# A change to a kernel

A Trainium2 kernel in Tile for eight cores. Each change is traced through the code before it is run; then its result is given, and at the end why.

## The inputs

From the reference program:

~~~python
kernel_name = 'mk_prb_d1_jaxref_r4_ac90a2'
_drawn_inputs = setup_float32
def setup_float32(seed: int=0):
    np.random.seed(seed)
    _w = jnp.asarray
    def _L0_attn_setup():
        import jax, jax.numpy as jnp
        import numpy as np
        EMBED_DIM = 256
        NUM_HEADS = 16
        HEAD_DIM = EMBED_DIM // NUM_HEADS
        B, T = (2, 512)
        key = jax.random.key(0)
        ks = jax.random.split(key, 7)
        s = 0.02
        return {'x': jax.random.normal(ks[0], (B, T, EMBED_DIM), dtype=jnp.float32), 'Wq': jax.random.normal(ks[1], (EMBED_DIM, EMBED_DIM), dtype=jnp.float32) * s, 'bq': jax.random.normal(ks[2], (EMBED_DIM,), dtype=jnp.float32) * s, 'Wkv': jax.random.normal(ks[3], (2 * HEAD_DIM, EMBED_DIM), dtype=jnp.float32) * s, 'bkv': jax.random.normal(ks[4], (2 * HEAD_DIM,), dtype=jnp.float32) * s, 'Wo': jax.random.normal(ks[5], (EMBED_DIM, EMBED_DIM), dtype=jnp.float32) * s, 'bo': jax.random.normal(ks[6], (EMBED_DIM,), dtype=jnp.float32) * s}
    _L0_attn_in = _L0_attn_setup()
    def _L0_ffn_setup():
        import jax, jax.numpy as jnp
        import numpy as np
        from jax import lax
        TOP_K = 1
        key = jax.random.key(0)
        ks = jax.random.split(key, 9)
        B, N, C = (4, 512, 256)
        E, L, R = (6, 100, 16)
        return {'feats': jax.random.normal(ks[0], (B, N, C), jnp.float32), 'A': jax.random.normal(ks[1], (E, L, R), jnp.float32) * 0.05, 'B': jax.random.normal(ks[2], (E, R, C), jnp.float32) * 0.05, 'w_gate': jax.random.normal(ks[3], (C, E), jnp.float32) * 0.02, 'wt_w': jax.random.normal(ks[4], (C, C), jnp.float32) * (1.0 / np.sqrt(C)), 'wt_b': jax.random.normal(ks[5], (C,), jnp.float32) * 0.01, 'wd_w': jax.random.normal(ks[6], (C, C), jnp.float32) * (1.0 / np.sqrt(C)), 'wd_b': jax.random.normal(ks[7], (C,), jnp.float32) * 0.01, 'scale': jnp.full((1,), 0.001, jnp.float32)}
    _L0_ffn_in = _L0_ffn_setup()
    _d = {'L0_attn_x': _L0_attn_in['x'], 'L0_attn_Wq': _L0_attn_in['Wq'], 'L0_attn_bq': _L0_attn_in['bq'], 'L0_attn_Wkv': _L0_attn_in['Wkv'], 'L0_attn_bkv': _L0_attn_in['bkv'], 'L0_attn_Wo': _L0_attn_in['Wo'], 'L0_attn_bo': _L0_attn_in['bo'], 'L0_ffn_A': _L0_ffn_in['A'], 'L0_ffn_B': _L0_ffn_in['B'], 'L0_ffn_w_gate': _L0_ffn_in['w_gate'], 'L0_ffn_wt_w': _L0_ffn_in['wt_w'], 'L0_ffn_wt_b': _L0_ffn_in['wt_b'], 'L0_ffn_wd_w': _L0_ffn_in['wd_w'], 'L0_ffn_wd_b': _L0_ffn_in['wd_b'], 'L0_ffn_scale': _L0_ffn_in['scale']}
    _x0 = _d['L0_attn_x']
    _d['L0_attn_x'] = jax.random.normal(jax.random.fold_in(jax.random.key(0), 1), (16, 512, 256), dtype=_x0.dtype)
    del _x0
    return _d
def setup_float32(seed=0):
    import zlib
    import numpy as np
    out = dict(_drawn_inputs(seed))
    spreads = {}
    factors = {'L0_attn_Wq': 8.0,
     'L0_attn_bq': 8.0,
     'L0_attn_Wkv': 8.0,
     'L0_attn_bkv': 8.0,
     'L0_attn_Wo': 8.0,
     'L0_attn_bo': 5.436,
     'L0_ffn_A': 8.0,
     'L0_ffn_B': 8.0,
     'L0_ffn_w_gate': 8.0,
     'L0_ffn_wt_w': 8.0,
     'L0_ffn_wt_b': 8.0,
     'L0_ffn_wd_w': 8.0,
     'L0_ffn_wd_b': 8.0}
    for name, (base, spread) in spreads.items():
        noise = np.random.default_rng([zlib.crc32(name.encode()), seed]).standard_normal(out[name].shape)
        drawn = base * np.exp(spread * noise) if base else spread * noise
        out[name] = jnp.asarray(drawn.astype(out[name].dtype))
    for name, factor in factors.items():
        out[name] = (out[name] * factor).astype(out[name].dtype)
    return out
def setup_inputs():
    return {k: jnp.asarray(v).astype(jnp.bfloat16) for k, v in setup_float32(0).items()}
~~~

## The kernel

This version passes the check below.

~~~python
from contextlib import ExitStack
from concourse import bass, mybir
from concourse.masks import make_identity
from concourse.kernels.custom_comms.mesh import tile_mesh_allgather_device
from concourse.libnrt import PhysicalAddress, get_dma_mask_from_physical, logical_to_physical_core_id
BF = mybir.dt.bfloat16
F32 = mybir.dt.float32
ALU = mybir.AluOpType
ACTF = mybir.ActivationFunctionType
AX = mybir.AxisListType
SHIFT = 60.0
BIG = float(2**19)
Z_LO, Z_HI = 1e-35, 1e30
LOG_TINY = -103.97208
LOG_EPS = -15.942385
COLS_PER_SLOT = 500.0
def input_shard_spec():
    return {"L0_attn_x": (("core_a", "core_b", "hbm"), None, None)}
def kernel(tc, ins, outs):
    nc = tc.nc
    out = outs[0]
    x = ins["L0_attn_x"]
    with (
        tc.sbuf_pool(name="const", bufs=1) as cp,
        tc.sbuf_pool(name="work", bufs=2) as wp,
        tc.psum_pool(name="psa", bufs=1) as psa,
        tc.psum_pool(name="psb", bufs=1) as psb,
        tc.psum_pool(name="po", bufs=1) as po,
        tc.psum_pool(name="pm", bufs=2) as pm,
        tc.manual_schedule(),
        ExitStack() as stack,
    ):
        every = cp.tile([128, 7, 8, 256], BF, name="every")
        outsb = cp.tile([128, 8, 256], BF, name="outsb")
        xb = [cp.tile([128, 4, 256], BF, name=f"xb{b}") for b in range(2)]
        xv = [x[b].rearrange("(a h t) c -> h a t c", h=4, t=4) for b in range(2)]
        def load(eng, name, shape, src):
            t = cp.tile(shape, BF, name=name)
            eng.dma_start(t[:], src)
            return t
        nc.sync.dma_start(xb[0][:, 0:2], xv[0][:, :, 0:2])
        nc.scalar.dma_start(xb[0][:, 2:4], xv[0][:, :, 2:4])
        kp_ = lambda n: ins[n].rearrange("(k p) e -> p k e", p=128)
        row = lambda ap, n: ap.rearrange("(o c) -> o c", o=1).broadcast_to([n, ap.shape[0]])
        wq = load(nc.sync, "wq", [128, 2, 256], kp_("L0_attn_Wq"))
        wkv = load(nc.scalar, "wkv", [32, 256], ins["L0_attn_Wkv"][:, :])
        nc.scalar.preload_act_table_set("natural_log_exp_and_others")
        braw = cp.tile([32, 4, 16], BF, name="braw")
        nc.sync.dma_start(braw[0:4], ins["L0_attn_bq"].rearrange("(h t d) -> t h d", t=4, d=16))
        nc.sync.dma_start(braw[4:5], ins["L0_attn_bkv"][0:16].rearrange("(o p d) -> p o d", o=1, p=1)
                          .broadcast_to([1, 4, 16]))
        bvb = load(nc.sync, "bvb", [128, 16], row(ins["L0_attn_bkv"][16:32], 128))
        At = load(nc.sync, "At", [100, 6, 16], ins["L0_ffn_A"].rearrange("e l r -> l e r"))
        Bt = load(nc.sync, "Bt", [96, 256], ins["L0_ffn_B"].rearrange("e r c -> (e r) c"))
        wt = load(nc.sync, "wt", [128, 2, 256], kp_("L0_ffn_wt_w"))
        wd = load(nc.sync, "wd", [128, 2, 256], kp_("L0_ffn_wd_w"))
        wo = load(nc.sync, "wo", [128, 2, 256], kp_("L0_attn_Wo"))
        scl = load(nc.sync, "scl", [128, 1], row(ins["L0_ffn_scale"], 128))
        wtb = load(nc.sync, "wtb", [128, 2], ins["L0_ffn_wt_b"].rearrange("(k p) -> p k", p=128))
        wdb = load(nc.sync, "wdb", [1, 256], row(ins["L0_ffn_wd_b"], 1))
        bob = load(nc.sync, "bob", [128, 256], row(ins["L0_attn_bo"], 128))
        nc.sync.dma_start(xb[1][:], xv[1])
        wg = load(nc.sync, "wg", [128, 2, 6], kp_("L0_ffn_w_gate"))
        wz = cp.tile([128, 512], BF, name="wz")
        nc.vector.memset(wz[:], 0.0)
        load_cols = [0.0]
        def free(ap):
            n = 1
            for d in ap.shape[1:]:
                n *= d
            return n
        def mm(o, lhsT, rhs, **kw):
            load_cols[0] += free(rhs) * lhsT.shape[0] / 128 * (0.25 if o.shape[0] == 32 else 1.0)
            nc.tensor.matmul(o, lhsT, rhs, **kw)
        def tr(o, i, idn):
            load_cols[0] += i.shape[0] * i.shape[0] / 128
            nc.tensor.transpose(o, i, idn)
        def keep_warm(o, n):
            for _ in range(n):
                mm(o, wz[:, 0:128], wz[:], start=True, stop=True)
        ident = cp.tile([128, 128], BF, name="ident")
        make_identity(nc, ident[:])
        epsb = cp.tile([128, 1], F32, name="epsb")
        nc.vector.memset(epsb[:], 1e-5)
        wqT = cp.tile([128, 2, 4, 4, 32], BF, name="wqT")
        nc.vector.memset(wqT[:], 0.0)
        wkT = cp.tile([128, 2, 4, 32], BF, name="wkT")
        nc.vector.memset(wkT[:], 0.0)
        bpad = cp.tile([32, 4, 32], BF, name="bpad")
        nc.gpsimd.memset(bpad[:], 0.0)
        nc.gpsimd.memset(bpad[:, :, 16:17], 1.0)
        nc.gpsimd.memset(bpad[0:4, :, 16:17], -4.0 * SHIFT)
        wvT = cp.tile([128, 2, 16], BF, name="wvT")
        VA = cp.tile([128, 2, 4, 17], BF, name="vaug")
        vaug = [VA[:, b] for b in range(2)]
        nc.vector.memset(VA[:], 1.0)
        nc.gpsimd.tensor_copy(bpad[0:5, :, 0:16], braw[0:5])
        bmask = cp.tile([96, 6], BF, name="bmask")
        nc.gpsimd.memset(bmask[:], 1.0)
        nc.gpsimd.affine_select(out=bmask[:], in_=bmask[:], compare_op=ALU.is_ge, fill=0.0, base=0,
                                pattern=[[-16, 6]], channel_multiplier=1)
        nc.gpsimd.affine_select(out=bmask[:], in_=bmask[:], compare_op=ALU.is_ge, fill=0.0, base=15,
                                pattern=[[16, 6]], channel_multiplier=-1)
        AI = cp.tile([128, 6, 100], BF, name="AI")
        nc.gpsimd.memset(AI[96:128], 1.0)
        nc.gpsimd.affine_select(out=AI[96:128], in_=AI[96:128], compare_op=ALU.is_equal, fill=0.0, base=0,
                                pattern=[[-1, 6], [0, 100]], channel_multiplier=1)
        nc.gpsimd.affine_select(out=AI[96:128], in_=AI[96:128], compare_op=ALU.not_equal, fill=1.0, base=-6,
                                pattern=[[0, 6], [0, 100]], channel_multiplier=1)
        nzm = cp.tile([120, 5], BF, name="nzm")
        nc.gpsimd.memset(nzm[:], 1.0)
        for e in range(6):
            nc.gpsimd.affine_select(out=nzm[:], in_=nzm[:], compare_op=ALU.not_equal, fill=0.0, base=-100 * e,
                                    pattern=[[120, 5]], channel_multiplier=1)
        GA = cp.tile([120, 5, 104], BF, name="GA")
        nc.gpsimd.memset(GA[:], 1.0)
        BW1 = cp.tile([128, 2, 104], BF, name="BW1")
        nc.gpsimd.memset(BW1[:], 0.0)
        e102 = cp.tile([1, 104], BF, name="e102")
        nc.gpsimd.memset(e102[:], 0.0)
        nc.gpsimd.memset(e102[:, 102:103], 1.0)
        ZT = cp.tile([128, 2, 512], BF, name="zT")
        zT = [ZT[:, b] for b in range(2)]
        ewt = cp.tile([128, 4, 6], F32, name="ewt")
        for e in range(6):
            nc.gpsimd.memset(ewt[:, :, e:e + 1], float(6 - e))
        mbs = cp.tile([128, 4, 8], BF, name="mbs")
        nc.gpsimd.memset(mbs[:], 0.0)
        def mt(shape, dt=F32):
            return pm.tile(shape, dt, name="m", tag="m")
        xn = [cp.tile([128, 4, 256], BF, name=f"xn{b}") for b in range(2)]
        XNT = cp.tile([128, 2, 2, 4, 128], BF, name="xnT")
        xnT = [XNT[:, b] for b in range(2)]
        lnst = [cp.tile([128, 4, 6], F32, name=f"lnst{b}") for b in range(2)]
        lnmv = [cp.tile([128, 4, 2], F32, name=f"lnmv{b}") for b in range(2)]
        lnr = [cp.tile([128, 2, 4], F32, name=f"lnr{b}") for b in range(2)]
        def ln_stats(b, t):
            nc.vector.bn_stats(lnst[b][:, t, :], xb[b][:, t, :])
            nc.vector.bn_aggr(lnmv[b][:, t, :], lnst[b][:, t, :])
        lnsq = cp.tile([128, 2], F32, name="lnsq")
        lnjk = cp.tile([128, 2, 256], BF, name="lnjk")
        def ln_stats_act(b, t):
            nc.scalar.activation(lnjk[:, 0], xb[b][:, t, :], ACTF.Copy, scale=1.0 / 256, accum_out=lnsq[:, 0:1])
            nc.scalar.activation(lnjk[:, 1], xb[b][:, t, :], ACTF.Square, scale=1.0 / 16, accum_out=lnsq[:, 1:2])
        def ln_stats_act2(b, t):
            nc.vector.tensor_copy(lnmv[b][:, t, 0:1], lnsq[:, 0:1])
            nc.vector.scalar_tensor_tensor(lnmv[b][:, t, 1:2], lnsq[:, 0:1], lnsq[:, 0:1], lnsq[:, 1:2],
                                           ALU.mult, ALU.subtract, reverse1=True)
        def ln_rstd(b, t0, t1):
            nc.scalar.activation(lnr[b][:, 0, t0:t1], lnmv[b][:, t0:t1, 1], ACTF.Ln, bias=epsb[:])
            nc.scalar.activation(lnr[b][:, 1, t0:t1], lnr[b][:, 0, t0:t1], ACTF.Exp, scale=-0.5)
        def ln_norm(b, t):
            nc.vector.tensor_scalar(xn[b][:, t, :], xb[b][:, t, :], lnmv[b][:, t, 0:1], lnr[b][:, 1, t:t + 1],
                                    ALU.subtract, ALU.mult)
        def ln_T(b, h, copy):
            tp = mt([128, 2, 2, 128], BF)
            for t in range(2):
                for k in range(2):
                    tr(tp[:, k, t, :], xn[b][:, 2 * h + t, k * 128:(k + 1) * 128], ident[:])
            copy(xnT[b][:, :, 2 * h:2 * h + 2, :], tp[:])
        bqT = cp.tile([128, 4], F32, name="bqT")
        bkT = cp.tile([128, 1], F32, name="bkT")
        tqk = {}
        def prep_q_mm():
            tq = tqk[0] = psa.tile([128, 2, 256], BF, name="tq", tag="sa")
            for k in range(2):
                for o in range(2):
                    tr(tq[:, k, o * 128:(o + 1) * 128], wq[:, o, k * 128:(k + 1) * 128], ident[:])
        def prep_q_ev():
            for k in range(2):
                nc.scalar.activation(wqT[:, k, :, :, 0:16],
                                     tqk[0][:, k].rearrange("p (h t d) -> p t h d", t=4, d=16), ACTF.Copy, scale=0.25)
        def prep_kv_mm():
            tk = tqk[1] = psb.tile([128, 2, 32], BF, name="tk", tag="sb")
            for k in range(2):
                tr(tk[:, k, :], wkv[:, k * 128:(k + 1) * 128], ident[0:32, 0:32])
        def prep_kv_ev():
            tk = tqk[1]
            nc.vector.tensor_copy(wkT[:, :, :, 0:16],
                                  tk[:, :, 0:16].rearrange("p k (o d) -> p k o d", o=1).broadcast_to([128, 2, 4, 16]))
            nc.vector.tensor_copy(wvT[:], tk[:, :, 16:32])
        def prep_b():
            tb = psa.tile([128, 32], BF, name="tb", tag="sa")
            tr(tb[:], bpad[:].rearrange("p j d -> p (j d)"), ident[0:32, 0:32])
            nc.vector.tensor_scalar(bqT[:], tb[:, 0:4], 0.25, None, ALU.mult)
            nc.vector.tensor_copy(bkT[:], tb[:, 4:5])
        woT = cp.tile([128, 2, 256], BF, name="woT")
        wdTs = cp.tile([128, 2, 256], BF, name="wdTs")
        wtT = cp.tile([128, 2, 256], BF, name="wtT")
        sclf = cp.tile([128, 1], F32, name="sclf")
        def prep_T(dst, src, scale=None):
            t = mt([128, 2, 256], BF)
            for k in range(2):
                for o in range(2):
                    tr(t[:, k, o * 128:(o + 1) * 128], src[:, o, k * 128:(k + 1) * 128], ident[:])
            if scale is None:
                nc.vector.tensor_copy(dst[:], t[:])
            else:
                nc.vector.tensor_scalar(dst[:], t[:], scale, None, ALU.mult)
        AT = cp.tile([96, 100], BF, name="AT")
        BT = cp.tile([128, 2, 96], BF, name="BT")
        BW = cp.tile([104, 256], BF, name="BW")
        wdbs = cp.tile([1, 256], BF, name="wdbs")
        def prep_A():
            ta = mt([96, 100], BF)
            tr(ta[:], At[:].rearrange("l e r -> l (e r)"), ident[0:100, 0:100])
            nc.vector.tensor_copy(AT[:], ta[:])
            nc.gpsimd.tensor_tensor(AI[0:96], AT[:].rearrange("p (o l) -> p o l", o=1).broadcast_to([96, 6, 100]),
                                    bmask[:].rearrange("p (e o) -> p e o", o=1).broadcast_to([96, 6, 100]), ALU.mult)
        def prep_GA():
            tg = mt([120, 5, 102], BF)
            for i in range(5):
                tr(tg[:, i, :], AI[0:102].rearrange("p e l -> p (e l)")[:, i * 120:(i + 1) * 120],
                                    ident[0:102, 0:102])
            nc.vector.tensor_tensor(GA[:, :, 0:102], tg[:],
                                    nzm[:].rearrange("p (i o) -> p i o", o=1).broadcast_to([120, 5, 102]), ALU.mult)
        def prep_B():
            tb = mt([128, 2, 96], BF)
            for k in range(2):
                tr(tb[:, k, :], Bt[:, k * 128:(k + 1) * 128], ident[0:96, 0:96])
            nc.vector.tensor_copy(BT[:], tb[:])
        def prep_BW1():
            t = mt([128, 2, 96])
            for d in range(2):
                for c in range(2):
                    mm(t[:, d, :], wtT[:, c, d * 128:(d + 1) * 128], BT[:, c, :],
                                     start=c == 0, stop=c == 1)
            nc.vector.tensor_copy(BW1[:, :, 0:96], t[:])
        def prep_wtb():
            nc.gpsimd.tensor_copy(BW1[:, :, 96:102],
                                  wtb[:].rearrange("p (k o) -> p k o", o=1).broadcast_to([128, 2, 6]))
        def prep_BW():
            t = mt([104, 256])
            for d in range(2):
                mm(t[:], BW1[:, d, :], wdTs[:, d, :], start=d == 0, stop=False)
            mm(t[:], e102[:], wdbs[:], start=False, stop=True)
            nc.vector.tensor_copy(BW[:], t[:])
        KT = cp.tile([128, 2, 4, 128], BF, name="kT")
        kT = [KT[:, b] for b in range(2)]
        def kproj(b, h, act):
            kp = mt([128, 2, 128])
            for k in range(2):
                mm(kp[:].rearrange("p a s -> p (a s)"), wkT[:, k].rearrange("p j d -> p (j d)"),
                                 xnT[b][:, k, 2 * h:2 * h + 2].rearrange("p a s -> p (a s)"), start=k == 0, stop=k == 1)
            if act:
                nc.scalar.activation(kT[b][:, 2 * h:2 * h + 2], kp[:], ACTF.Identity, bias=bkT[:])
            else:
                nc.vector.tensor_scalar(kT[b][:, 2 * h:2 * h + 2], kp[:], bkT[:], None, ALU.add)
        def vproj(b):
            vps = mt([128, 4, 16])
            for c in range(4):
                for k in range(2):
                    mm(vps[:, c, :], xnT[b][:, k, c, :], wvT[:, k, :], start=k == 0, stop=k == 1)
            nc.vector.tensor_tensor(vaug[b][:, :, 0:16], vps[:],
                                    bvb[:].rearrange("p (o d) -> p o d", o=1).broadcast_to([128, 4, 16]), ALU.add)
        qst = {}
        qps = {}
        def qproj(b, tau):
            qp = qps[b, tau] = mt([128, 512])
            qs = qst[b, tau] = wp.tile([128, 512], BF, name="qs")
            for k in range(2):
                mm(qp[:], wqT[:, k, tau].rearrange("p h d -> p (h d)"),
                   xnT[b][:, k].rearrange("p t (h a) -> p a h t", h=4), start=k == 0, stop=k == 1)
            nc.vector.tensor_scalar(qs[:], qp[:], bqT[:, tau:tau + 1], None, ALU.add)
        def qproj_halves(b, tau):
            qs = qst[b, tau] = wp.tile([128, 512], BF, name="qs")
            qv = qs[:].rearrange("p (a h t) -> p t h a", h=4, t=4)
            for i in range(2):
                qp = psb.tile([128, 256], F32, name="qh", tag="sb") if i == 0 else mt([128, 256])
                for k in range(2):
                    mm(qp[:], wqT[:, k, tau].rearrange("p h d -> p (h d)"),
                       xnT[b][:, k, 2 * i:2 * i + 2].rearrange("p t s -> p (t s)"), start=k == 0, stop=k == 1)
                src = qp[:].rearrange("p (t h a) -> p t h a", t=2, h=4)
                if i == 0:
                    nc.scalar.activation(qv[:, 0:2], src, ACTF.Identity, bias=bqT[:, tau:tau + 1])
                else:
                    nc.vector.tensor_scalar(qv[:, 2:4], src, bqT[:, tau:tau + 1], None, ALU.add)
        RING = 20
        ring = cp.tile([128, 16, RING, 32], BF, name="ring")
        rzc = cp.tile([128, 140], F32, name="rzc")
        rzall = rzc[:, 0:128].rearrange("p (b t h) -> p b t h", b=2, t=4)
        rzf = rzc[:, 128:140]
        r1 = cp.tile([128, 8, 256], F32, name="r1")
        gb = cp.tile([128, 6, 256], F32, name="gb")
        FUSED = ((1, 2), (1, 3))
        obs, ons, chs = {}, {}, {}
        budget = [0.0]
        wu = po.tile([128, 512], F32, name="wu", tag="o")
        def fill(cols):
            budget[0] = max(budget[0] + cols - load_cols[0], -128.0)
            load_cols[0] = 0.0
            while budget[0] >= 120 and junk:
                mm(junk[-1][:, 272:512], wz[:, 0:128], wz[:, 0:240], start=False, stop=True, skip_group_check=True)
                budget[0] -= 240
                load_cols[0] = 0.0
        junk = [wu]
        def scores(unit, wide):
            pool, tag, n = (psa, "sa", 3) if wide else (psb, "sb", 2)
            s = pool.tile([128, n, 512], F32, name=tag, tag=tag)
            for i, (b, tau, c, hq) in enumerate(unit):
                mm(s[:, i, :], kT[b][32 * hq:32 * hq + 32, c, :], qst[b, tau][32 * hq:32 * hq + 32, :],
                   start=True, stop=True)
            m = len(unit)
            b, tau, c, hq = unit[0]
            r = (64 * b + 16 * tau + 4 * c + hq) % RING
            assert r + m <= RING
            nc.scalar.activation(ring[:, :, r:r + m, :].rearrange("p h s a -> p s h a"),
                                 s[:, 0:m].rearrange("p s (h a) -> p s h a", a=32), ACTF.Exp)
        def pv(b, tau, c, h):
            first = c == 0 and h == 0
            if first:
                obt = po.tile([128, 512], F32, name="ob", tag="o")
                junk.append(obt)
                obs[b, tau] = obt[:, 0:272].rearrange("p (h d) -> p h d", d=17)
            r = (64 * b + 16 * tau + 4 * c) % RING
            mm(obs[b, tau][:, h, :], ring[:, h, r:r + 4, :].rearrange("p s a -> p (s a)"), vaug[b][:, c, :],
               start=first, stop=c == 3, skip_group_check=True)
        def norm(b, tau):
            ob = obs[b, tau]
            rz = rzall[:, b, tau, :]
            nc.vector.reciprocal(rz, ob[:, :, 16])
            on = wp.tile([128, 16, 16], BF, name="on")
            nc.vector.tensor_tensor(on[:], ob[:, :, 0:16],
                                    rz.rearrange("p (h o) -> p h o", o=1).broadcast_to([128, 16, 16]), ALU.mult)
            ons[b, tau] = on
        def chainT(b, tau):
            on = ons[b, tau]
            tp = mt([128, 2, 128], BF)
            for k in range(2):
                tr(tp[:, k, :], on[:].rearrange("p h d -> p (h d)")[:, k * 128:(k + 1) * 128], ident[:])
            oT = wp.tile([128, 2, 128], BF, name="oT")
            nc.vector.tensor_copy(oT[:], tp[:])
            chs[b, tau] = oT
        def chainO(b, tau, last=None):
            oT = chs[b, tau]
            ap_ = mt([128, 512])
            for k in range(2):
                mm(ap_[:, 0:256], oT[:, k, :], woT[:, k, :], start=k == 0, stop=k == 1)
            dst = outsb if ((b, tau) in FUSED if last is None else last) else r1
            nc.vector.tensor_tensor(dst[:, b * 4 + tau, :], ap_[:, 0:256], r1[:, b * 4 + tau, :], ALU.add)
        def resid(b, t):
            i8 = b * 4 + t
            nc.gpsimd.tensor_tensor(r1[:, i8, :], xb[b][:, t, :], xn[b][:, t, :], ALU.add)
            nc.gpsimd.tensor_tensor(r1[:, i8, :], r1[:, i8, :], bob[:], ALU.add)
        def fin(i8):
            nc.gpsimd.tensor_tensor(outsb[:, i8, :], r1[:, i8, :], gb[:, i8, :], ALU.add)
        pf = [cp.tile([120, 5, 4, 128], BF, name=f"pf{b}") for b in range(2)]
        GT = [cp.tile([104, 4, 128], BF, name=f"GT{b}") for b in range(2)]
        bc6 = lambda ap: ap.rearrange("p (t o) -> p t o", o=1).broadcast_to([128, 4, 6])
        def ffn_zT(b):
            z = mt([96, 512])
            for k in range(2):
                mm(z[:], BT[:, k, :], xnT[b][:, k].rearrange("p a s -> p (a s)"),
                                 start=k == 0, stop=k == 1)
            nc.vector.tensor_copy(zT[b][0:96, :], z[:])
        def ffn_gate1(b):
            gl = mt([128, 4, 6])
            for t in range(4):
                for k in range(2):
                    mm(gl[:, t, :], xnT[b][:, k, t, :], wg[:, k, :], start=k == 0, stop=k == 1)
            m1 = wp.tile([128, 4], F32, name="m1")
            nc.vector.tensor_reduce(m1[:], gl[:], AX.X, ALU.max)
            eq = wp.tile([128, 4, 6], F32, name="eq")
            nc.vector.tensor_tensor(eq[:], gl[:], bc6(m1[:]), ALU.is_ge)
            nc.vector.tensor_tensor(eq[:], eq[:], ewt[:], ALU.mult)
            m2 = wp.tile([128, 4], F32, name="m2")
            nc.vector.tensor_reduce(m2[:], eq[:], AX.X, ALU.max)
            nc.vector.tensor_tensor(eq[:], eq[:], bc6(m2[:]), ALU.is_equal)
            nc.vector.tensor_scalar(mbs[:, :, 0:6], eq[:], 1.0, BIG, ALU.subtract, ALU.mult)
        def ffn_gate2(b):
            mtp = mt([8, 4, 128], BF)
            for t in range(4):
                tr(mtp[:, t, :], mbs[:, t, :], ident[:])
            nc.vector.tensor_copy(zT[b][96:104, :], mtp[:].rearrange("p t s -> p (t s)"))
        AIf = AI[0:103].rearrange("p e l -> p (e l)")
        def ffn_scores(b, part, rows=102):
            i0, n, pool, tag = ((0, 3, psa, "sa"), (3, 2, psb, "sb"))[part]
            s = pool.tile([128, n, 512], F32, name=tag, tag=tag)
            for ii in range(n):
                i = i0 + ii
                mm(s[0:120, ii, :], AIf[0:rows, i * 120:(i + 1) * 120], zT[b][0:rows, :],
                                 start=True, stop=True)
            nc.scalar.activation(pf[b][:, i0:i0 + n], s[0:120, 0:n, :].rearrange("p i (a s) -> p i a s", a=4),
                                 ACTF.Exp, scale=1.0 / 16.0)
            budget[0] += COLS_PER_SLOT * n
        gns, gts = {}, {}
        def ffn_G(b, half=None):
            if half != 1:
                gts[b] = mt([128, 4, 104])
            g = gts[b]
            for t in range(4) if half is None else (2 * half, 2 * half + 1):
                for i in range(5):
                    mm(g[:, t, :], pf[b][:, i, t, :], GA[:, i, :], start=i == 0, stop=i == 4)
            if half == 0:
                return
            rz = rzf[:, 4 * b:4 * b + 4]
            nc.vector.reciprocal(rz, g[:, :, 102])
            gn = wp.tile([128, 4, 104], BF, name="gn")
            nc.vector.tensor_tensor(gn[:], g[:], rz.rearrange("p (t o) -> p t o", o=1).broadcast_to([128, 4, 104]),
                                    ALU.mult)
            gns[b] = gn
        def ffn_GT(b):
            gt = mt([104, 4, 128], BF)
            for t in range(4):
                tr(gt[:, t, :], gns[b][:, t, :], ident[:])
            nc.vector.tensor_copy(GT[b][:], gt[:])
        def ffn_out(b, t, add=None):
            i8 = b * 4 + t
            u = mt([128, 256])
            for k in range(2):
                mm(u[:], xnT[b][:, k, t, :], wdTs[:, k, :], start=k == 0, stop=False)
            mm(u[:], GT[b][0:103, t, :], BW[0:103, :], start=False, stop=True)
            a = wp.tile([128, 256], F32, name="a")
            nc.vector.tensor_scalar(a[:], u[:], LOG_TINY, LOG_EPS - LOG_TINY, ALU.is_lt, ALU.mult)
            add = (b, t) in FUSED if add is None else add
            g = gb[:, i8, :] if not add else wp.tile([128, 256], F32, name="g")[:]
            nc.vector.scalar_tensor_tensor(g, u[:], LOG_TINY, a[:], ALU.max, ALU.add)
            if add:
                nc.gpsimd.tensor_tensor(r1[:, i8, :], r1[:, i8, :], g, ALU.add)
        bad = cp.tile([128, 2], BF, name="bad")
        flg = cp.tile([128, 8, 2], BF, name="flg")
        cc = stack.enter_context(tc.collective(replica_groups=[list(range(8))], shared_outs=[every[:], flg[:]], sems=5))
        keep_warm(wu[:], 7)
        prep_q_mm()
        prep_kv_mm()
        keep_warm(wu[:], 2)
        ln_stats_act(0, 3)
        ln_stats(0, 0)
        ln_stats(0, 1)
        ln_rstd(0, 0, 2)
        ln_stats(0, 2)
        ln_stats_act2(0, 3)
        ln_rstd(0, 2, 4)
        prep_q_ev()
        ln_norm(0, 0)
        ln_norm(0, 1)
        ln_norm(0, 2)
        ln_norm(0, 3)
        prep_kv_ev()
        ln_T(0, 0, nc.scalar.copy)
        prep_b()
        ln_T(0, 1, nc.vector.tensor_copy)
        kproj(0, 0, True)
        qproj_halves(0, 0)
        chunks = ((0, 4), (4, 6), (6, 7), (7, 8))
        def send(i):
            t0, t1 = chunks[i]
            last = i == len(chunks) - 1
            engs = [mybir.EngineType.Pool, mybir.EngineType.SP] + [mybir.EngineType.Activation] * last
            for arm in tc.SwitchCoreId(engs):
                rank = arm.logical % 8
                root = logical_to_physical_core_id(arm.logical % 128 - rank, arm.node_id_4, trn_type="TRN2")
                if rank:
                    pa = PhysicalAddress.from_phys(root, node_id=arm.node_id_4)
                    cc.remote_dma(every[:, rank - 1, t0:t1, :].rearrange("p t c -> p (t c)"),
                                  outsb[:, t0:t1, :].rearrange("p t c -> p (t c)"),
                                  remote_sem=cc.sems[i], pid=pa.pnc, routing_id=pa.rid,
                                  dma_engine_mask=get_dma_mask_from_physical(int(arm) % 128, root))
                else:
                    if i == 0:
                        cc.wait_entry_barrier(synchronizes=[every[:]])
                    inc = 0
                    for r in range(1, 8):
                        src = logical_to_physical_core_id(arm.logical % 128 + r, arm.node_id_4, trn_type="TRN2")
                        inc += bin(get_dma_mask_from_physical(src, root)).count("1")
                    cc.wait_inc(cc.sems[i], inc, acquire=[every[:, :, t0:t1, :]])
                    b, s0, s1 = t0 // 4, t0 % 4, t0 % 4 + t1 - t0
                    ov = out.rearrange("(r b) (a h t) c -> b h a r t c", b=2, h=4, t=4)[b]
                    nc.sync.dma_start(ov[:, :, 0, s0:s1], outsb[:, t0:t1, :])
                    for h in range(4):
                        eng = nc.scalar if last and h % 2 else nc.sync
                        eng.dma_start(ov[h, :, 1:8, s0:s1], every[32 * h:32 * h + 32, :, t0:t1, :])
        H = {}
        def at(b, u, *fns):
            H.setdefault((b, u), []).extend(fns)
        def wd_prep():
            nc.vector.tensor_copy(sclf[:], scl[:])
            nc.vector.tensor_scalar(wdbs[:], wdb[:], sclf[0:1, :], None, ALU.mult)
            prep_T(wdTs, wd, sclf[:])
        L = lambda f, *a: (lambda: f(*a))
        cp_v = nc.vector.tensor_copy
        def q_at(b, u, tau, bb=None):
            at(b, u, L(qproj, b if bb is None else bb, tau))
        P = [(0, 0), (0, 1), (0, 2), (0, 3), (1, 0), (1, 1), (1, 2), (1, 3)]
        for u, p in zip((3, 9, 15, 22, 29, 35, 41), P[1:]):
            at(0, u, L(qproj, *p))
        at(0, 0, L(kproj, 0, 1, False), L(vproj, 0), prep_wtb, L(resid, 0, 0))
        at(0, 1, prep_A, prep_B, L(resid, 0, 1))
        at(0, 2, L(prep_T, wtT, wt), L(resid, 0, 2))
        at(0, 4, L(prep_T, woT, wo), L(ln_stats, 1, 0))
        at(0, 5, wd_prep, L(ln_stats, 1, 1), L(resid, 0, 3))
        at(0, 6, prep_BW1, L(ln_stats, 1, 2))
        at(0, 7, prep_BW, L(ln_stats, 1, 3))
        at(0, 8, L(ln_rstd, 1, 0, 4))
        at(0, 9, L(ln_norm, 1, 0))
        at(0, 10, L(ln_norm, 1, 1))
        at(0, 11, L(ffn_zT, 0))
        at(0, 12, L(ln_norm, 1, 2))
        at(0, 13, L(ffn_gate1, 0), L(ln_norm, 1, 3))
        at(0, 16, L(ffn_gate2, 0))
        at(0, 17, L(ln_T, 1, 0, cp_v), *[L(resid, 1, t) for t in range(4)])
        at(0, 19, L(ffn_scores, 0, 0), L(ln_T, 1, 1, cp_v), L(ffn_scores, 0, 1))
        at(0, 20, L(kproj, 1, 0, False), L(kproj, 1, 1, False))
        at(0, 21, L(vproj, 1))
        at(0, 23, L(ffn_gate1, 1))
        at(0, 24, prep_GA)
        at(0, 28, L(ffn_zT, 1))
        at(0, 26, L(ffn_G, 0, 0))
        at(0, 27, L(ffn_G, 0, 1))
        at(0, 30, L(ffn_gate2, 1))
        at(0, 31, L(ffn_GT, 0))
        at(0, 32, L(ffn_out, 0, 0))
        at(0, 33, L(ffn_scores, 1, 0), L(ffn_out, 0, 1), L(ffn_scores, 1, 1), L(fin, 0))
        at(0, 34, L(fin, 1))
        at(0, 36, L(ffn_out, 0, 2))
        at(0, 37, L(ffn_out, 0, 3), L(fin, 2), L(fin, 3))
        at(0, 38, L(ffn_G, 1, 0))
        at(0, 39, L(ffn_G, 1, 1), L(send, 0))
        at(0, 41, L(ffn_GT, 1))
        at(0, 42, L(ffn_out, 1, 0))
        at(0, 43, L(ffn_out, 1, 1), L(fin, 4))
        at(0, 45, L(ffn_out, 1, 2), L(fin, 5))
        at(0, 47, L(ffn_out, 1, 3), L(send, 1))
        at(0, 50, L(send, 2))
        LAG = 2
        pending = []
        later = []
        gu = hold_until = 0
        held = None
        load_cols[0] = 0.0
        slots = [(b, tau, c, hq) for b in range(2) for tau in range(4) for c in range(4) for hq in range(4)]
        while slots:
            n = (3, 2)[gu % 2]
            unit, slots = slots[:n], slots[n:]
            scores(unit, gu % 2 == 0)
            filled = False
            quota = 16 if n == 3 else 10
            while pending and pending[0][0] <= gu - LAG and quota:
                it = pending[0][1]
                if it[:2] != held and gu < hold_until:
                    break
                pv(*pending.pop(0)[1])
                quota -= 1
                if it[2] == 3 and it[3] == 15:
                    held = it[:2]
                    fill(COLS_PER_SLOT * n)
                    filled = True
                    hold_until = gu + 2
                    norm(*held)
                    later.append([2, L(chainT, *held)])
                    later.append([4, L(chainO, *held)])
            for it in later:
                if it[0] == 0:
                    it[1]()
                it[0] -= 1
            later = [it for it in later if it[0] >= 0]
            for f in H.get((0, gu), []):
                f()
            if not filled:
                fill(COLS_PER_SLOT * n)
            pending += [(gu, (bb, tau, c, h)) for bb, tau, c, hq in unit if hq == 3 for h in range(16)]
            gu += 1
        while pending:
            pv(*pending.pop(0)[1])
        norm(1, 3)
        chainT(1, 3)
        chainO(1, 3)
        send(3)
        okt = wp.tile([128, 136], F32, name="okt")
        nc.vector.tensor_scalar(okt[:], rzc[:, 0:136], Z_LO, None, ALU.is_ge)
        nc.vector.scalar_tensor_tensor(okt[:], rzc[:, 0:136], Z_HI, okt[:], ALU.is_le, ALU.mult)
        okm = wp.tile([128, 1], F32, name="okm")
        nc.vector.tensor_reduce(okm[:], okt[:], AX.X, ALU.min)
        nc.vector.tensor_scalar(bad[:], okm[:].broadcast_to([128, 2]), -1.0, 1.0, ALU.mult, ALU.add)
        cc.remote_dma_broadcast_einops(flg[:], bad[:], remote_sem=cc.sems[4], repeat="R p f -> S p R f")
        cc.wait_inc(cc.sems[4], 16, acquire=[flg[:]])
        anyb = cp.tile([128, 1], BF, name="anyb")
        nc.vector.tensor_reduce(anyb[:], flg[:].rearrange("p r f -> p (r f)"), AX.X, ALU.max)
        one1 = cp.tile([128, 1], BF, name="one1")
        nc.vector.memset(one1[:], 1.0)
        fsum = mt([1, 1])
        mm(fsum[:], anyb[:], one1[:], start=True, stop=True)
        fint = cp.tile([1, 1], mybir.dt.int32, name="fint")
        nc.vector.tensor_copy(fint[:], fsum[:])
        stack.close()
        flag = nc.values_load(fint[:], min_val=0, max_val=128)
        with tc.If(flag > 0, preferred_fallthrough_block=False):
            identf = cp.tile([128, 128], F32, name="identf")
            nc.vector.tensor_copy(identf[:], ident[:])
            mpad = cp.tile([128, 4, 4, 32], F32, name="mpad")
            nc.vector.memset(mpad[:], 0.0)
            for b in range(2):
                for t in range(4):
                    resid(b, t)
            pf.append(pf[0])
            GT.append(GT[0])
            with tc.For_i(0, 2, 1) as b:
                db = bass.ds(b, 1)
                zT.append(ZT[:, db].rearrange("p o s -> p (o s)"))
                xnT.append(XNT[:, db].rearrange("p o k t s -> p (o k) t s"))
                kb = cp.tile([128, 4, 128], BF, name="kb")
                nc.vector.tensor_copy(kb[:], KT[:, db].rearrange("p o c s -> p (o c) s"))
                kT.append(kb)
                nc.vector.memset(mbs[:], 0.0)
                ffn_gate1(2)
                ffn_gate2(2)
                for t in range(4):
                    st_ = psb.tile([128, 2, 512], F32, name="sb", tag="sb")
                    for h in range(2):
                        mm(st_[:, h, 0:300], zT[2][0:102, 128 * t:128 * t + 128], AIf[0:102, 300 * h:300 * h + 300],
                           start=True, stop=True)
                    mx = wp.tile([128, 1], F32, name="mx")
                    nc.vector.tensor_reduce(mx[:], st_[:, :, 0:300], AX.XY, ALU.max)
                    nc.vector.tensor_scalar(mbs[:, t, 6:7], mx[:], -1.0, None, ALU.mult)
                ffn_gate2(2)
                ffn_scores(2, 0, 103)
                ffn_scores(2, 1, 103)
                ffn_G(2)
                ffn_GT(2)
                for t in range(4):
                    u = mt([128, 256])
                    for k in range(2):
                        mm(u[:], xnT[2][:, k, t, :], wdTs[:, k, :], start=k == 0, stop=False)
                    mm(u[:], GT[2][0:103, t, :], BW[0:103, :], start=False, stop=True)
                    a = wp.tile([128, 256], F32, name="a")
                    nc.vector.tensor_scalar(a[:], u[:], LOG_TINY, LOG_EPS - LOG_TINY, ALU.is_lt, ALU.mult)
                    g = wp.tile([128, 256], F32, name="g")
                    nc.vector.scalar_tensor_tensor(g[:], u[:], LOG_TINY, a[:], ALU.max, ALU.add)
                    rr = r1[:, bass.ds(b * 4 + t, 1), :].rearrange("p o c -> p (o c)")
                    nc.vector.tensor_tensor(rr, rr, g[:], ALU.add)
                with tc.For_i(0, 4, 1) as tau:
                    one = bass.ds(tau, 1)
                    qp = mt([128, 512])
                    qs = wp.tile([128, 512], BF, name="qs")
                    for k in range(2):
                        nc.tensor.matmul(qp[:], wqT[:, k, one].rearrange("p o h d -> p (o h d)"),
                                         xnT[2][:, k].rearrange("p t (h a) -> p a h t", h=4),
                                         start=k == 0, stop=k == 1)
                    nc.vector.tensor_scalar(qs[:], qp[:], bqT[:, one], None, ALU.add)
                    for nb in range(4):
                        for hq in range(4):
                            pool, tag, n = ((psa, "sa", 3), (psb, "sb", 2))[hq % 2]
                            sm = pool.tile([128, n, 512], F32, name=tag, tag=tag)
                            mm(sm[:, 0, :], qs[32 * hq:32 * hq + 32, 128 * nb:128 * nb + 128],
                               kT[2][32 * hq:32 * hq + 32].rearrange("p c s -> p (c s)"), start=True, stop=True)
                            mx = wp.tile([128, 1], F32, name="mx")
                            nc.vector.tensor_reduce(mx[:], sm[:, 0, :], AX.X, ALU.max)
                            nc.vector.tensor_scalar(mpad[:, nb, hq, 16:17], mx[:], -1.0, None, ALU.mult)
                    tm = mt([128, 4, 128])
                    for nb in range(4):
                        tr(tm[:, nb, :], mpad[:, nb].rearrange("p h d -> p (h d)"), identf[:])
                    tms = wp.tile([128, 512], F32, name="tms")
                    nc.vector.tensor_copy(tms[:], tm[:].rearrange("p n s -> p (n s)"))
                    nc.vector.scalar_tensor_tensor(qs[:], qp[:], bqT[:, one], tms[:], ALU.add, ALU.add)
                    obt = po.tile([128, 512], F32, name="ob", tag="o")
                    ob = obt[:, 0:272].rearrange("p (h d) -> p h d", d=17)
                    mm(obt[:, 0:272], wz[:, 0:128], wz[:, 0:272], start=True, stop=False, skip_group_check=True)
                    with tc.For_i(0, 4, 1) as c:
                        bc = bass.ds(b * 4 + c, 1)
                        kc = wp.tile([128, 128], BF, name="kc")
                        nc.vector.tensor_copy(kc[:], kb[:, bass.ds(c, 1), :].rearrange("p o s -> p (o s)"))
                        vc = VA[:].rearrange("p b c d -> p (b c) d")[:, bc, :].rearrange("p o d -> p (o d)")
                        for hp in range(2):
                            s2 = psb.tile([128, 2, 512], F32, name="sb", tag="sb")
                            for i in range(2):
                                hq = 2 * hp + i
                                mm(s2[:, i, :], kc[32 * hq:32 * hq + 32], qs[32 * hq:32 * hq + 32, :],
                                   start=True, stop=True)
                            nc.scalar.activation(ring[:, :, 2 * hp:2 * hp + 2, :].rearrange("p h s a -> p s h a"),
                                                 s2[:].rearrange("p s (h a) -> p s h a", a=32), ACTF.Exp)
                        for h in range(16):
                            mm(ob[:, h, :], ring[:, h, 0:4, :].rearrange("p s a -> p (s a)"), vc,
                               start=False, stop=False, skip_group_check=True)
                    rz = wp.tile([128, 16], F32, name="rz")
                    nc.vector.reciprocal(rz[:], ob[:, :, 16])
                    on = wp.tile([128, 16, 16], BF, name="on")
                    nc.vector.tensor_tensor(on[:], ob[:, :, 0:16],
                                            rz[:].rearrange("p (h o) -> p h o", o=1).broadcast_to([128, 16, 16]),
                                            ALU.mult)
                    ons[2, 0] = on
                    chainT(2, 0)
                    ap_ = mt([128, 512])
                    for k in range(2):
                        mm(ap_[:, 0:256], chs[2, 0][:, k, :], woT[:, k, :], start=k == 0, stop=k == 1)
                    rs = bass.ds(b * 4 + tau, 1)
                    nc.vector.tensor_tensor(outsb[:, rs, :].rearrange("p o c -> p (o c)"), ap_[:, 0:256],
                                            r1[:, rs, :].rearrange("p o c -> p (o c)"), ALU.add)
            ev2 = cp.tile([128, 8, 2048], BF, name="ev2")
            tile_mesh_allgather_device(tc, ev2[:], outsb[:].rearrange("p a c -> p (a c)"), "R P F -> S P R F",
                                       replica_groups=[list(range(8))])
            for r in range(8):
                for b in range(2):
                    nc.sync.dma_start(out[2 * r + b].rearrange("(a h t) c -> h a t c", h=4, t=4),
                                      ev2[:, r, 1024 * b:1024 * b + 1024].rearrange("p (t c) -> p t c", t=4))
~~~

## The check

Each version is built for the chip and then run in the instruction-level simulator with its race detector on. The run must end, and the outputs must be finite and agree with the reference within bounds. A version can fail by a data race, a semaphore race, a deadlock, NaN or inf, wrong values, a read of memory that it has not written, or a refusal by the build. The simulator fills memory that was never written with NaN and refuses most reads of bytes that still belong to an earlier tile. Tile gives a tile its slot at its first write; tiles of one tag take their slots in the order in which the code first writes them, while other ready work may be reordered; a deadlock over slots is found when the kernel is built.

## Change 1, to the kernel above

~~~diff
--- before.py
+++ after.py
@@ -14,6 +14,7 @@
 LOG_TINY = -103.97208
 LOG_EPS = -15.942385
 COLS_PER_SLOT = 500.0
+PE_UNIT = 0.8
 def input_shard_spec():
     return {"L0_attn_x": (("core_a", "core_b", "hbm"), None, None)}
 def kernel(tc, ins, outs):
@@ -63,6 +64,7 @@
         wg = load(nc.sync, "wg", [128, 2, 6], kp_("L0_ffn_w_gate"))
         wz = cp.tile([128, 512], BF, name="wz")
         nc.vector.memset(wz[:], 0.0)
+        pe_us = [0.0]
         load_cols = [0.0]
         def free(ap):
             n = 1
@@ -71,9 +73,11 @@
             return n
         def mm(o, lhsT, rhs, **kw):
             load_cols[0] += free(rhs) * lhsT.shape[0] / 128 * (0.25 if o.shape[0] == 32 else 1.0)
+            pe_us[0] += max(free(rhs) * 0.42e-3, 0.05)
             nc.tensor.matmul(o, lhsT, rhs, **kw)
         def tr(o, i, idn):
             load_cols[0] += i.shape[0] * i.shape[0] / 128
+            pe_us[0] += 0.06
             nc.tensor.transpose(o, i, idn)
         def keep_warm(o, n):
             for _ in range(n):
@@ -534,7 +538,15 @@
             unit, slots = slots[:n], slots[n:]
             scores(unit, gu % 2 == 0)
             filled = False
-            quota = 16 if n == 3 else 10
+            began = pe_us[0]
+            for it in later:
+                if it[0] == 0:
+                    it[1]()
+                it[0] -= 1
+            later = [it for it in later if it[0] >= 0]
+            for f in H.get((0, gu), []):
+                f()
+            quota = max(4, min(22, int((PE_UNIT - pe_us[0] + began) / 0.034)))
             while pending and pending[0][0] <= gu - LAG and quota:
                 it = pending[0][1]
                 if it[:2] != held and gu < hold_until:
@@ -547,15 +559,8 @@
                     filled = True
                     hold_until = gu + 2
                     norm(*held)
-                    later.append([2, L(chainT, *held)])
-                    later.append([4, L(chainO, *held)])
-            for it in later:
-                if it[0] == 0:
-                    it[1]()
-                it[0] -= 1
-            later = [it for it in later if it[0] >= 0]
-            for f in H.get((0, gu), []):
-                f()
+                    later.append([1, L(chainT, *held)])
+                    later.append([3, L(chainO, *held)])
             if not filled:
                 fill(COLS_PER_SLOT * n)
             pending += [(gu, (bb, tau, c, h)) for bb, tau, c, hq in unit if hq == 3 for h in range(16)]
~~~

### Trace

1. Hunks in order.
 - `PE_UNIT = 0.8` and `pe_us` are build-time floats.
 - `mm` and `tr` add to `pe_us`; no operand changes.
 - In the slot loop, `later` and the `H` hooks move before the `pv` loop. `quota` goes from 16/10 to 4..22, based on hook cost. This touches the order of `ring`, `ob`, `r1` and `outsb` accesses.
 - The `chainT`/`chainO` counters go from 2/4 to 1/3.

2. Counters. An entry added at gu with 1 becomes 0 at gu+1 and runs at gu+2. One with 3 runs at gu+4. Formerly 2 and 4 were decremented in the same trip, which also gave gu+2 and gu+4. This closes: the delays are equal. Entries still in `later` when `while slots` ends are never run, and the tail names only `chainT(1, 3)` and `chainO(1, 3)`.

3. Deadlines. Trip 2k scores slots 5k..5k+2 and trip 2k+1 scores 5k+3 and 5k+4; 128 slots give gu 0..50. Group g is slots 4g..4g+3 and 16 `pv` calls. For g = 5m+j its calls become eligible at gu 8m+{3,4,6,8,9}. `RING = 20`, so `scores` overwrites it at 8m+{8,9,11,12,14}, and its calls must be emitted a trip earlier. Does the new quota keep to that?

4. Costs: `qproj` and `ffn_zT` .43, `ffn_gate1` .4, `ffn_gate2` and `ffn_GT` .24, `ffn_out` .3226, half `ffn_G` .5, `chainT` .12, `chainO` .215. No hook gives 22.
 - gu 3: quota 10; gu 4: 16; gu 5 finishes g1; gu 6 does g2; gu 8 does g3. Tile (0,0) ends at 8.
 - (0,1) ends at 14.
 - From 16: 12, 16, 4 (the rest available), then 4, 10, 11, 7. (0,2) ends at 22.
 - From 24: 11, 22, 4, 8, 10, 9. (0,3) ends at 29; its `chainO` is at 33, before `fin(3)` at 37. Batch 0 closes.

5. Batch 1, resuming at 31 after `hold_until`: 12, 14, 4, 22, 10 make 62, so the last 2 calls of (1,0) fall at 36. The hold lasts until 38. At 38, `chainT` and half of `ffn_G` cost .62, quota 5. At 39 the other half gives quota 8. That is 13 of g20's 16 calls. At 40 `scores` writes slots 100..102 into ring 0..2 before `pv` reads ring 0..3 for heads 13..15. Tile's dependencies follow program order, so no race arises; those heads simply read newer exponentials. This is a wrong-values fault.

6. Continuing: 40 has `chainO`, quota 17 (3 of g20, 14 of g21). At 41 `qproj` plus `ffn_GT` gives the floor of 4. At 42 and 43 quota 14 each; g23 keeps 2, done at 44. So (1,1) ends at 44 and its `chainO` runs at 48. But `fin(5)` at 45 reads `r1` for index 5, and `send(1)` at 47 sends `outsb` rows 4..5. That token block leaves without its attention term: a second wrong-values fault, also fixed in program order.

7. Tile (1,2) starts at 46 after the hold. Quotas: 46 with `chainT` 19 or 20, 47 with `ffn_out` 14, 48 with `chainO` 17, so 50 or 51 of 64. The rest go at 49 with quota 22. `norm(1,2)` is at 49, and `chainT(1,2)` is due at 51, `chainO(1,2)` at 53. The last trip is 50, so both are dropped.

8. Who else writes `outsb[:, 6]`? `(1, 2)` is in `FUSED`, so `chainO` would write `outsb` directly; `fin` is hooked only for 0..5. The only other writer is inside `tc.If(flag > 0)`, later and conditional. Yet `at(0, 50, L(send, 2))` sends chunk (6, 7): `cc.remote_dma(... outsb[:, t0:t1, :] ...)`, and rank 0 also stores it by `nc.sync.dma_start(ov[:, :, 0, s0:s1], outsb[:, t0:t1, :])`. `outsb` is a const tile with that row never written, so the DMA reads bytes that nothing filled. The memory holds NaN there.

9. Remaining places. `wu`/`ob` sharing one slot: `junk.append(obt)` still precedes the first `pv`, and the held `fill` still precedes `norm`, so this closes. `qs` and psum "m" tiles keep their allocation order in the hooks. No engine operand is new, so no hardware rule on operands is touched. Semaphore counts in `send` are unchanged and no deadlock appears: dropping `chainT`/`chainO` removes producers without leaving a generated wait on them.

10. Ranking. The stale-ring and missing-attention faults are finite and would show only in the final comparison. The read of never-written `outsb[:, 6]` by `send(2)` is certain on every schedule and is met during the run, before any comparison. A report as NaN in the output is the nearest alternative. The forecast is a failure by reading memory never written.

Verdict before the run: it reads memory that it has not written, or goes out of bounds (chance of passing: 3 in 100).

### Result

The version read memory that it had not written, or went out of bounds.

~~~text
concourse.bass_interp.WorkerFailure: Worker process crashed during simulation: 2 (exit code 1)
Worker 2 raised RuntimeError: Attempt to read data for sbuf tensor outsb_115 (id: 7) accessed memory that's uninitialized
~~~

## Trying a fix

Steps 7 and 8 found it: worker 2's `send(2)` reads unwritten `outsb_115`, row 6, since `chainO(1, 2)` was dropped. Progress must end (1,2) by trip 46. Flooring the quota at 16/10 supplies that and also mends steps 5 and 6; a late drain of `later` would not.

~~~diff
--- before.py
+++ after.py
@@ -547,5 +547,5 @@
             for f in H.get((0, gu), []):
                 f()
-            quota = max(4, min(22, int((PE_UNIT - pe_us[0] + began) / 0.034)))
+            quota = max(16 if n == 3 else 10, min(22, int((PE_UNIT - pe_us[0] + began) / 0.034)))
             while pending and pending[0][0] <= gu - LAG and quota:
                 it = pending[0][1]
~~~

With the floor, no tile ends later than under the fixed quotas. Tile (1,1) ends at 40, so `chainO` precedes `fin(5)`; (1,2) ends at 46, so `chainO` runs at 50, before `send(2)`. Every ring group is read before its overwrite. The margin at 50 is zero, but group 27 has its 16 calls there at 46. The new risk is PSUM `m` order: at most one chain tile falls between the `ffn_G` halves, and two slots hold both. Chance of passing: 92 in 100.

The patched version passed the check.

The run confirms that the floor removes the refused read; no chip ran it. The outputs agreed within bounds, and the recount below finds the faults of steps 5 and 6 mended too. The patch cures the fault. It gives up the change's lower quotas beside heavy hooks; rises to 22, hooks first and the 1/3 counters stay. The message names `outsb_115`, not row 6 or `send(2)`; those follow from the code. The loop still drops leftover `later` entries silently, a place for a build-time assert.

## Why change 1 failed

The code sets the rule: `chainO` runs four trips after `norm` and `later` runs before the `H` hooks, so the send at trip 50 needs `norm(1, 2)` by 46, when `LAG = 2` first frees group 27. There is no slack. The fixed quotas 16 and 10 protected this. Tile orders only accesses that exist. On a chip (not run), by the code, a row nobody computed would be sent.

The trace in hindsight. The forecast of the failure was right. Steps 7 and 8 decided it, and they hold. Step 5 names only group 20 as stale; the same test also catches groups 21, 23 and 24, whose late calls fall at 41, 44 and 46, after `scores` has rewritten their ring slots. The result settles step 10's doubt between a refused read and NaN. In the patched version group 20 is done by 36, groups 21, 23 and 24 by 38, 40 and 42, and `chainO(1, 1)` runs at 44, before `fin(5)` at 45.

To carry over. When a build-time scheduler's quota changes while other work is pinned to fixed trips, replay the trips for each pinned reader and for the loop's end: a producer that slips past either comes after its reader or is silently dropped, and Tile's dependencies cannot restore it.
